# Attention score pipeline: separate ring depths for fp32 and fp16 weights, deeper score lead, and relocated scratch views

A Trainium2 kernel in raw Bass, reviewed for correctness before it was run.

## The reference

~~~python
import numpy as np
import jax
import jax.numpy as jnp
def _softmax(x, axis=-1):
    return jax.nn.softmax(x, axis=axis)
def _gelu(x):
    return jax.nn.gelu(x, approximate=True)
def _silu(x):
    return jax.nn.silu(x)
def _sigmoid(x):
    return jax.nn.sigmoid(x)
def _layernorm(x, axis=-1, eps=1e-05):
    m = jnp.mean(x, axis=axis, keepdims=True)
    v = jnp.var(x, axis=axis, keepdims=True)
    return (x - m) / jnp.sqrt(v + eps)
def _scatter_add(tgt, idx, src, axis=0):
    return tgt.at[idx].add(src)
def _segment_sum(src, seg, n):
    return jax.ops.segment_sum(src, seg, n)
kernel_name = 'mk_adaln_d1_jaxref_r8_fa9763'
def setup_inputs(seed: int=0):
    np.random.seed(seed)
    _w = jnp.asarray
    def _L0_attn_setup():
        import jax, jax.numpy as jnp
        import numpy as np
        import math
        B, S, DM, H, F = (2, 256, 128, 16, 192)
        DH = F // 3
        MAX_BIAS = 8.0
        def _get_slopes(n):
            def pow2(n):
                start = 2.0 ** (-2.0 ** (-(math.log2(n) - 3)))
                return [start * start ** i for i in range(n)]
            if math.log2(n).is_integer():
                return pow2(n)
            cp2 = 2 ** math.floor(math.log2(n))
            return pow2(cp2) + _get_slopes(2 * cp2)[0::2][:n - cp2]
        def _rope_sin_cos(seq_len, dim):
            inv_freq = 1.0 / 10000.0 ** (jnp.arange(0, dim, 2, dtype=jnp.float32) / dim)
            freqs = jnp.outer(jnp.arange(seq_len, dtype=jnp.float32), inv_freq)
            sin = jnp.concatenate([jnp.sin(freqs), jnp.sin(freqs)], axis=-1)
            cos = jnp.concatenate([jnp.cos(freqs), jnp.cos(freqs)], axis=-1)
            return (sin, cos)
        def _rotate_half(x):
            x1, x2 = jnp.split(x, 2, axis=-1)
            return jnp.concatenate([-x2, x1], axis=-1)
        key = jax.random.key(seed)
        kx, kq, ko = jax.random.split(key, 3)
        x = jax.random.normal(kx, (B, S, DM), dtype=jnp.float32)
        w_qkv = jax.random.normal(kq, (DM, H, F), dtype=jnp.float32) * (1.0 / math.sqrt(DM))
        b_qkv = jnp.zeros((H, F), dtype=jnp.float32)
        w_out = jax.random.normal(ko, (H, DH, DM), dtype=jnp.float32) * (1.0 / math.sqrt(H * DH))
        b_out = jnp.zeros((DM,), dtype=jnp.float32)
        return {'x': x, 'w_qkv': w_qkv, 'b_qkv': b_qkv, 'w_out': w_out, 'b_out': b_out}
    _L0_attn_in = _L0_attn_setup()
    def _L0_ffn_setup():
        import jax, jax.numpy as jnp
        import numpy as np
        B, S, D, H, E = (4, 256, 128, 512, 8)
        THRESHOLD = 0.5
        key = jax.random.key(seed)
        ks = jax.random.split(key, 7)
        s_in = 1.0 / np.sqrt(D)
        s_h = 1.0 / np.sqrt(H)
        return {'x': jax.random.normal(ks[0], (B, S, D), dtype=jnp.float32), 'Wg': jax.random.uniform(ks[1], (D, E), jnp.float32, -s_in, s_in), 'bg': jax.random.uniform(ks[2], (E,), jnp.float32, -s_in, s_in), 'W1': jax.random.uniform(ks[3], (E, D, H), jnp.float32, -s_in, s_in), 'b1': jax.random.uniform(ks[4], (E, H), jnp.float32, -s_in, s_in), 'W2': jax.random.uniform(ks[5], (E, H, D), jnp.float32, -s_h, s_h), 'b2': jax.random.uniform(ks[6], (E, D), jnp.float32, -s_h, s_h)}
    _L0_ffn_in = _L0_ffn_setup()
    _L0_c = _w((lambda *s: np.random.randn(*s).astype(np.float32) * 0.05)(1, 128))
    _L0_wmod = _w((lambda *s: np.random.randn(*s).astype(np.float32) * 0.05)(128, 6 * 128) * 128 ** (-0.5))
    _d = {'L0_attn_x': _L0_attn_in['x'], 'L0_attn_w_qkv': _L0_attn_in['w_qkv'], 'L0_attn_b_qkv': _L0_attn_in['b_qkv'], 'L0_attn_w_out': _L0_attn_in['w_out'], 'L0_attn_b_out': _L0_attn_in['b_out'], 'L0_ffn_Wg': _L0_ffn_in['Wg'], 'L0_ffn_bg': _L0_ffn_in['bg'], 'L0_ffn_W1': _L0_ffn_in['W1'], 'L0_ffn_b1': _L0_ffn_in['b1'], 'L0_ffn_W2': _L0_ffn_in['W2'], 'L0_ffn_b2': _L0_ffn_in['b2'], 'L0_c': _L0_c, 'L0_wmod': _L0_wmod}
    _x0 = _d['L0_attn_x']
    _d['L0_attn_x'] = jax.random.normal(jax.random.fold_in(jax.random.key(seed), 1), (1, 2048, 128), dtype=_x0.dtype)
    del _x0
    return _d
def reference(L0_attn_x, L0_attn_w_qkv, L0_attn_b_qkv, L0_attn_w_out, L0_attn_b_out, L0_ffn_Wg, L0_ffn_bg, L0_ffn_W1, L0_ffn_b1, L0_ffn_W2, L0_ffn_b2, L0_c, L0_wmod):
    def _L0_attn_ref(x, w_qkv, b_qkv, w_out, b_out):
        import jax, jax.numpy as jnp
        import numpy as np
        import math
        B, S, DM, H, F = (2, 256, 128, 16, 192)
        DH = F // 3
        MAX_BIAS = 8.0
        def _get_slopes(n):
            def pow2(n):
                start = 2.0 ** (-2.0 ** (-(math.log2(n) - 3)))
                return [start * start ** i for i in range(n)]
            if math.log2(n).is_integer():
                return pow2(n)
            cp2 = 2 ** math.floor(math.log2(n))
            return pow2(cp2) + _get_slopes(2 * cp2)[0::2][:n - cp2]
        def _rope_sin_cos(seq_len, dim):
            inv_freq = 1.0 / 10000.0 ** (jnp.arange(0, dim, 2, dtype=jnp.float32) / dim)
            freqs = jnp.outer(jnp.arange(seq_len, dtype=jnp.float32), inv_freq)
            sin = jnp.concatenate([jnp.sin(freqs), jnp.sin(freqs)], axis=-1)
            cos = jnp.concatenate([jnp.cos(freqs), jnp.cos(freqs)], axis=-1)
            return (sin, cos)
        def _rotate_half(x):
            x1, x2 = jnp.split(x, 2, axis=-1)
            return jnp.concatenate([-x2, x1], axis=-1)
        b, s, dm = x.shape
        h, f = (w_qkv.shape[1], w_qkv.shape[2])
        dh = f // 3
        qkv = jnp.einsum('bsd,dhf->bshf', x, w_qkv) + b_qkv
        q, k, v = jnp.split(qkv, 3, axis=-1)
        sin, cos = _rope_sin_cos(s, dh)
        sin, cos = (sin[:, None, :], cos[:, None, :])
        q = q * cos + _rotate_half(q) * sin
        k = k * cos + _rotate_half(k) * sin
        q = q.transpose(0, 2, 1, 3)
        k = k.transpose(0, 2, 1, 3)
        v = v.transpose(0, 2, 1, 3)
        scores = jnp.einsum('bhqd,bhkd->bhqk', q, k) / jnp.sqrt(jnp.float32(f))
        slopes = jnp.asarray(_get_slopes(h), dtype=jnp.float32)
        pos = jnp.arange(s, dtype=jnp.float32)
        rel = pos[None, :] - pos[:, None]
        rel = jnp.where(rel > 0, 0.0, rel)
        alibi = rel[None, :, :] * slopes[:, None, None] * MAX_BIAS
        scores = scores + alibi[None]
        causal = jnp.tril(jnp.ones((s, s), dtype=jnp.float32))
        scores = jnp.where(causal == 0, -1000000000.0, scores)
        weights = jax.nn.softmax(scores, axis=-1)
        attn = jnp.einsum('bhqk,bhkd->bhqd', weights, v).transpose(0, 2, 1, 3)
        return jnp.einsum('bshd,hdm->bsm', attn, w_out) + b_out
    def _L0_ffn_ref(x, Wg, bg, W1, b1, W2, b2):
        import jax, jax.numpy as jnp
        import numpy as np
        B, S, D, H, E = (4, 256, 128, 512, 8)
        THRESHOLD = 0.5
        b, s, d = x.shape
        x_flat = x.reshape(-1, d)
        probs = jax.nn.sigmoid(x_flat @ Wg + bg)
        mask = (probs > THRESHOLD).astype(x_flat.dtype)
        weights = probs * mask
        h = jax.nn.relu(jnp.einsum('td,edh->eth', x_flat, W1) + b1[:, None, :])
        expert_out = jnp.einsum('eth,ehd->etd', h, W2) + b2[:, None, :]
        combined = jnp.einsum('te,etd->td', weights, expert_out)
        return combined.reshape(b, s, d)
    x = L0_attn_x
    mod = (_silu(L0_c) @ L0_wmod).reshape(L0_c.shape[0], 6, 1, -1)
    sa, ca, ga, sb, cb, gb = (mod[:, 0], mod[:, 1], mod[:, 2], mod[:, 3], mod[:, 4], mod[:, 5])
    ga = (2 * (ga >= 0) - 1) * jnp.maximum(jnp.abs(ga), 0.25)
    gb = (2 * (gb >= 0) - 1) * jnp.maximum(jnp.abs(gb), 0.25)
    h = _layernorm(x, axis=-1) * (1 + ca) + sa
    x = x + ga * _L0_attn_ref(h, L0_attn_w_qkv, L0_attn_b_qkv, L0_attn_w_out, L0_attn_b_out)
    h = _layernorm(x, axis=-1) * (1 + cb) + sb
    x = x + gb * _L0_ffn_ref(h, L0_ffn_Wg, L0_ffn_bg, L0_ffn_W1, L0_ffn_b1, L0_ffn_W2, L0_ffn_b2)
    return x
_drawn_inputs = setup_inputs
def setup_inputs(seed=0):
    import zlib
    import numpy as np
    out = dict(_drawn_inputs(seed))
    spreads = {'L0_attn_b_qkv': (0.0, 0.303), 'L0_attn_b_out': (0.0, 0.328)}
    factors = {'L0_ffn_bg': 4.637, 'L0_ffn_b1': 8.0, 'L0_ffn_b2': 7.133}
    for name, (base, spread) in spreads.items():
        noise = np.random.default_rng([zlib.crc32(name.encode()), seed]).standard_normal(out[name].shape)
        drawn = base * np.exp(spread * noise) if base else spread * noise
        out[name] = jnp.asarray(drawn.astype(out[name].dtype))
    for name, factor in factors.items():
        out[name] = (out[name] * factor).astype(out[name].dtype)
    return out
~~~

## The kernel before

This version passed the check below.

Parts that the change does not touch are left out, as marked.

~~~python
import math
from contextlib import ExitStack
import concourse.bass as bass
from concourse import mybir
F32 = mybir.dt.float32
F32R = mybir.dt.float32r
BF16 = mybir.dt.bfloat16
F16 = mybir.dt.float16
ALU = mybir.AluOpType
ACT = mybir.ActivationFunctionType
AX = mybir.AxisListType
P = 128
T = 2048
D = 128
H = 16
DH = 64
NT = T // P
TB = 512
NB = T // TB
TPB = TB // P
E = 8
HID = 512
HC = HID // P
EPS = 1e-5
QKW = 256
NEXT = 4
KA = DH + NEXT
KM = KA + 1
VW = DH + 1
NP = 6
LOW_LEAD = 1
LEAD = 3
SHIFT = math.log(32.0)
CREDIT = 64
STEPS = []
for _b in range(NB):
    for _kt in range(TPB * (_b + 1)):
        _d = max(0, _kt - TPB * _b)
        STEPS.append((_b, _kt, TB * _b + P * _d, TB - P * _d))
NS = len(STEPS)
BLOCK_END = [max(n for n, s in enumerate(STEPS) if s[0] == b) + 1 for b in range(NB)]
CHUNKS = []
for _qt in range(NT):
    for _k0 in range(0, P * (_qt + 1), TB):
        _n = min(TB, P * (_qt + 1) - _k0)
        CHUNKS.append((_qt, _k0, _n, _k0 + _n == P * (_qt + 1)))
NC = len(CHUNKS)
PROJ_AT = [1, 5, 8, 11]
TO_ROPE, TO_SUM, TO_HIGH, TO_LOW = 1, 2, 4, 5
SPLIT_AT = 20
MAX_FROM, MAX_TO = 9, 31
FINAL_AT = MAX_TO
LOW_BY = [int(j % 2 == 1 if j < 12 else j < MAX_TO) for j in range(NS)]
LOW_DONE = [LOW_BY[:_j + 1].count(LOW_BY[_j]) for _j in range(NS)]
LOW_ALL = [LOW_BY.count(0), LOW_BY.count(1)]
CHUNKS_AT = [[] for _ in range(NS)]
for _c in range(NC):
    CHUNKS_AT[MAX_FROM + _c * (MAX_TO - MAX_FROM) // NC].append(_c)
class Head:
    def __init__(self, pair, par):
        self.pair, self.par = pair, par
    def plus(self, n):
        k = self.par + n
        return Head(self.pair + k // 2, k % 2)
    def count(self, per, k):
        return self.pair * (2 * per) + (self.par * per + k + CREDIT)
    def turns(self, per):
        return self.pair * per + (per + CREDIT)
def wait(engine, semaphore, value):
    if not isinstance(value, int) or value > CREDIT:
        engine.wait_ge(semaphore, value)
def build(nc, x, c_col, wmod, cossin, ext, consts, wqk, bqk, wv, bv, wout, bout,
          wg, bg, w1, b1, w2, b2, out):
    ctx = ExitStack()
    with ctx:
        def sb(name, shape, dt):
            return ctx.enter_context(nc.sbuf_tensor(name, shape, dt))
        def ps(name):
            return ctx.enter_context(nc.psum_tensor(name, [P, 2, TB], F32))
        def sem(name):
            return ctx.enter_context(nc.semaphore(name))
        v_dram = nc.dram_tensor("v_scratch", [H, P, NT, 2, DH], F16).ap()
        att_dram = nc.dram_tensor("att_scratch", [T, H * DH], F32).ap()
        ext_dram = nc.dram_tensor("alibi_scratch", [H, 2, NEXT, T], F32R).ap()
        wt_dram = nc.dram_tensor("router_scratch", [E, T], F32).ap()
        psS, psM, psV, psJ = ps("psS"), ps("psM"), ps("psV"), ps("psJ")
        xt = sb("xt", [P, NT, D], F32)
        hTh = sb("hTh", [P, T], F32R)
        hTl = sb("hTl", [P, T], F32R)
        Kx = sb("Kx", [P, 2, T], F32R)
        Qx = sb("Qx", [P, 2, T], F32R)
        Kl = sb("Kl", [P, 2, T], F32R)
        Ql = sb("Ql", [P, 2, T], F32R)
        qk_parts = [sb("qk_parts_0", [P, 2, T], F32R), sb("qk_parts_1", [P, 2, T], F32R)]
        qk = sb("qk", [P, T], F32)
        rope_sin = sb("rope_sin", [P, 2, TB], F32)
        prob = sb("prob", [P, NP, TB], F32)
        cs = sb("cs", [P, 2, T], F32)
        wf = sb("wf", [P, 2, QKW], F32)
        wh = sb("wh", [P, 2, QKW], F32R)
        wl = sb("wl", [P, 2, QKW], F32R)
        bqk_sb = sb("bqk_sb", [P, 2, H], F32)
        v16 = sb("v16", [P, 2, NT, 2 * VW], F16)
        prob_hi = sb("prob_hi", [P, NP, TB], F16)
        prob_lo = sb("prob_lo", [P, NP, TB], F16)
        vscale = sb("vscale", [P, 4], F32)
        att = sb("att", [P, 2, NT, DH], F32)
        eye = sb("eye", [P, P], F32)
        eye16 = sb("eye16", [P, P], BF16)
        maskq = sb("maskq", [P, P], BF16)
        maskk = sb("maskk", [P, P], BF16)
        ones = sb("ones", [P, P], F32)
        mxp = sb("mxp", [P, NT, NB], F32)
        mx = sb("mx", [P, NT], F32)
        negm = sb("negm", [NT, P], F32R)
        rden = sb("rden", [P, TPB], F32)
        ccol = sb("ccol", [P, 4], F32)
        modc = sb("modc", [P, 8], F32)
        ga = sb("ga", [P, D], F32)
        stats = sb("stats", [P, NT, 6], F32)
        mv = sb("mv", [P, NT, 2], F32)
        rstd = sb("rstd", [P, NT], F32)
        brow = sb("brow", [1, 2, D], F32)
        bvc = sb("bvc", [P, 8], F32)
        wg_sb = sb("wg_sb", [P, E], F32)
        bg_sb = sb("bg_sb", [E, 2], F32)
        b1_sb = sb("b1_sb", [P, E * HC], F32)
        b2_sb = sb("b2_sb", [E, D], F32)
        wo_hi = sb("wo_hi", [P, 8 * D], F32R)
        wo_lo = sb("wo_lo", [P, 8 * D], F32R)
        qk_hi, qk_lo = qk_parts[0][:, 0, :], qk_parts[0][:, 1, :]
        stage = qk_parts[1][:].rearrange("p a b -> p (a b)").bitcast(F32)
        gtmp = prob[:, 4, 0:2 * D].rearrange("p (a b) -> p a b", b=D)
        x2 = prob[:, 5, 0:2 * D].rearrange("p (a b) -> p a b", b=D)
        xn2 = prob[:, 5, 2 * D:4 * D].rearrange("p (a b) -> p a b", b=D)
        masks = prob[:, 5, 0:2 * P].rearrange("p (a b) -> p a b", b=P)
        wo_f = stage[:, 0:8 * D]
        w_mod = prob[:, 0:2, :].rearrange("p a b -> p (a b)")[:, 0:6 * D]
        wv_f = att[:, 0, :, :].rearrange("p a b -> p (a b)")
        wv_abs = att[:, 1, :, :].rearrange("p a b -> p (a b)")
        k1h, k1l = (a[:].rearrange("p a b -> p (a b)") for a in (Kx, Qx))
        k2h, k2l = (a[:].rearrange("p a b -> p (a b)") for a in (Kl, Ql))
        w1_f = cs[:].rearrange("p a b -> p (a b)")
        w2_f = stage
        router = qk[0:E, :]
        h2 = prob[:, 0:NB, :].rearrange("p a b -> p (a b)")
        spread = [stage, cs[:].rearrange("p a b -> p (a b)")]
        acc, ctmp = rope_sin[:, 0, :], rope_sin[:, 1, :]
        gacc = att[:, 0, :, :].rearrange("p a b -> p (a b)")[:, 0:TB]
        s_ld = sem("setup_loaded")
        s_ld_tab = sem("tables_loaded")
        s_alibi = sem("alibi_rows_rounded")
        s_alibi_st = sem("alibi_rows_stored")
        s_ld_w1 = sem("expert_weights_1_loaded")
        s_ld_w2 = sem("expert_weights_2_loaded")
        s_v0 = sem("vector_setup_step")
        s_a0 = sem("scalar_setup_step")
        s_p0 = sem("tensor_setup_step")
        s_vproj = sem("value_tile_projected")
        s_vcopy_a = sem("value_tile_copied_by_scalar")
        s_vcopy_v = sem("value_tile_copied_by_vector")
        s_vst = [sem("value_tile_stored_0"), sem("value_tile_stored_1")]
        s_w = [sem("qk_weights_loaded_0"), sem("qk_weights_loaded_1")]
        s_v = [sem("values_loaded_0"), sem("values_loaded_1")]
        s_kx = [sem("high_operands_placed_0"), sem("high_operands_placed_1")]
        s_kq = [sem("low_operands_placed_0"), sem("low_operands_placed_1")]
        s_mrow = [sem("max_row_placed_0"), sem("max_row_placed_1")]
        s_att_st = [sem("attention_stored_0"), sem("attention_stored_1")]
        s_wh = sem("qk_weights_high")
        s_wl = sem("qk_weights_low")
        s_proj = sem("block_projected")
        s_rope = sem("rope_terms")
        s_qk = sem("rope_sum")
        s_hi = sem("qk_high_part")
        s_lo = sem("qk_low_part")
        s_mm = sem("max_chunk_scored")
        s_red = sem("max_chunk_reduced")
        s_m = sem("row_maxima")
        s_mt = sem("row_maxima_turned")
        s_neg = sem("row_maxima_negated")
        s_sc = sem("step_scored")
        s_exp = sem("step_exponentiated")
        s_pl = [sem("step_low_by_vector"), sem("step_low_by_gpsimd")]
        s_pv = sem("step_weighted")
        s_rden = sem("row_sums_inverted")
        s_att = sem("block_normalised")
        looped = [*s_w, *s_v, *s_kx, *s_kq, *s_mrow, *s_att_st, s_wh, s_wl, s_proj, s_rope, s_qk, s_hi, s_lo, s_mm, s_red, s_m, s_mt,
                  s_neg, s_sc, s_exp, *s_pl, s_pv, s_rden, s_att]
        s_at = [sem("attention_tile_loaded_0"), sem("attention_tile_loaded_1")]
        s_atT = sem("attention_tile_turned")
        s_ah = sem("attention_tile_high")
        s_al = sem("attention_tile_low")
        s_y = sem("tile_projected")
        s_x2 = sem("second_norm_step")
        s_xT = sem("normalised_tile_turned")
        s_sq = sem("tile_deviation")
        s_h2 = sem("modulated_tile")
        s_h2h = sem("modulated_block_high")
        s_h2l = sem("modulated_block_low")
        looped += [*s_at, s_atT, s_ah, s_al, s_y, s_x2, s_sq, s_xT, s_h2]
        s_z = sem("router_scored")
        s_ez = sem("router_exp")
        s_r = sem("router_step")
        s_wt_st = sem("router_weights_stored")
        s_wb = [sem("router_weights_spread_0"), sem("router_weights_spread_1")]
        s_fw = sem("expert_weights_split")
        s_fwh = sem("expert_weights_high")
        s_u = sem("hidden_scored")
        s_hf = sem("hidden_relu")
        s_hh = sem("hidden_high")
        s_hl = sem("hidden_low")
        s_dn = sem("hidden_consumed")
        s_o = sem("expert_biases")
        s_c = sem("expert_combined")
        s_yt = sem("output_turned")
        s_out = sem("output_tile")
        s_st = sem("output_stored")
        looped += [*s_wb, s_dn, s_u, s_hf, s_hh, s_hl, s_o, s_c, s_yt, s_out]
        block = ctx.enter_context(nc.Block())
        mark = {}
        ALL = {name: count * H + CREDIT for name, count in
               (("sc", NS), ("exp", NS), ("lo", NB), ("hi", NB), ("rope", 2 * NB), ("att", NB), ("neg", 1), ("pv", NS))}
        def slots(engine, slot):
            slot(Head(-1, 0), False, False, True)
            slot(Head(-1, 1), False, True, True)
            with engine.Fori(0, H // 2 - 1) as pair:
                slot(Head(pair, 0), True, True, True)
                slot(Head(pair, 1), True, True, True)
            slot(Head(H // 2 - 1, 0), True, True, False)
            slot(Head(H // 2 - 1, 1), True, False, False)
        def tiles(engine, step):
            step(Head(0, 0), True, False, False)
            step(Head(0, 1), True, True, False)
            with engine.Fori(1, NT // 2) as pair:
                step(Head(pair, 0), True, True, True)
                step(Head(pair, 1), True, True, True)
            step(Head(NT // 2, 0), False, True, True)
            step(Head(NT // 2, 1), False, False, True)
        def index(h):
            return h.pair * 2 + h.par
        def weights_low(engine, h, j):
            w = STEPS[j][3]
            wait(engine, s_exp, h.count(NS, j + 1))
            wait(engine, s_pv, h.count(NS, j + 1 - NP))
            engine.tensor_tensor(prob_lo[:, j % NP, 0:w], prob[:, j % NP, 0:w], prob_hi[:, j % NP, 0:w],
                                 ALU.subtract).then_inc(s_pl[LOW_BY[j]], 1)
        def hidden(buf, i):
            return buf[:, (i % 4) * TB:(i % 4 + 1) * TB]
        setup_loads = [
            (xt[:], x.rearrange("(n p) d -> p n d", p=P)), (ccol[:, 0:1], c_col), (w_mod, wmod),
            (eye[:], consts[:, 0, :]), (masks, consts[:, 1:3, :]), (wv_f, wv), (wo_f, wout), (bvc[:], bv), (brow[:, 0, :], bout),
            (bqk_sb[:], bqk), (wg_sb[:], wg), (bg_sb[:, 0:1], bg), (b1_sb[:], b1), (b2_sb[:], b2)]
        table_loads = [(stage[:, T:2 * T], ext.rearrange("h s r t -> (h s r) t")), (cs[:], cossin)]
        @block.vector
        def _(dve):
            n = [0]
            def link(ins, name=None):
                n[0] += 1
                ins.then_inc(s_v0, 1)
                dve.wait_ge(s_v0, n[0])
                if name:
                    mark[name] = n[0]
            link(dve.memset(ones[:], 1.0))
            link(dve.memset(mxp[:], -3.0e38))
            link(dve.memset(v16[:], 1.0))
            for par in range(2):
                link(dve.memset(Kx[64:96, par, :].bitcast(F32), 1.0), "ones")
            dve.wait_ge(s_ld, 16 * len(setup_loads))
            link(dve.tensor_copy(eye16[:], eye[:]))
            link(dve.tensor_copy(maskq[:], masks[:, 0, :]))
            link(dve.tensor_copy(maskk[:], masks[:, 1, :]))
            dve.wait_ge(s_a0, 1)
            link(dve.tensor_scalar(ccol[:, 2:3], ccol[:, 1:2], 1.0, None, ALU.add))
            link(dve.reciprocal(ccol[:, 3:4], ccol[:, 2:3]))
            link(dve.tensor_tensor(ccol[:, 1:2], ccol[:, 0:1], ccol[:, 3:4], ALU.mult))
            link(dve.tensor_scalar(gtmp[:, 0, :], ones[:], ccol[:, 1:2], None, ALU.mult), "silu")
            for t in range(NT):
                dve.bn_stats(stats[:, t, :], xt[:, t, :]).then_inc(s_v0, 1)
            n[0] += NT
            dve.wait_ge(s_v0, n[0])
            for t in range(NT):
                dve.bn_aggr(mv[:, t, :], stats[:, t, :]).then_inc(s_v0, 1)
            n[0] += NT
            dve.wait_ge(s_v0, n[0])
            link(dve.tensor_scalar(rstd[:], mv[:, :, 1], EPS, None, ALU.add), "var")
            dve.wait_ge(s_a0, 2)
            link(dve.reciprocal(rstd[:], rstd[:]))
            for t in range(NT):
                dve.tensor_scalar(qk[:, t * D:(t + 1) * D], xt[:, t, :], mv[:, t, 0:1], rstd[:, t:t + 1],
                                  ALU.subtract, ALU.mult).then_inc(s_v0, 1)
                n[0] += 1
                mark["xn", t] = n[0]
            dve.wait_ge(s_p0, 1)
            link(dve.tensor_copy(modc[:, 0:6], psJ[:, 0, 0:6]))
            link(dve.tensor_scalar(modc[:, 1:2], modc[:, 1:2], 1.0, None, ALU.add))
            link(dve.tensor_scalar(modc[:, 4:5], modc[:, 4:5], 1.0, None, ALU.add))
            link(dve.tensor_copy(ga[:], psJ[:, 1, 0:D]), "mod")
            for g, sg, mg in ((ga[:], gtmp[:, 0, :], gtmp[:, 1, :]),
                              (modc[:, 5:6], ccol[:, 2:3], ccol[:, 3:4])):
                link(dve.tensor_scalar(sg, g, 0.0, 2.0, ALU.is_ge, ALU.mult))
                link(dve.tensor_scalar(sg, sg, -1.0, None, ALU.add))
                link(dve.tensor_tensor(mg, g, sg, ALU.mult))
                link(dve.scalar_tensor_tensor(g, mg, 0.25, sg, ALU.max, ALU.mult))
            link(dve.tensor_scalar(bg_sb[:, 1:2], bg_sb[:, 0:1], -1.0, None, ALU.mult), "bg")
            for b in range(NB):
                dve.wait_ge(s_p0, 2 + b)
                if b >= 2:
                    dve.wait_ge(s_a0, b + 1)
                link(dve.tensor_scalar(rope_sin[:, b % 2, :], psS[:, b % 2, :], modc[:, 1:2], modc[:, 0:1],
                                       ALU.mult, ALU.add), ("hT", b))
                dve.wait_ge(s_a0, 3 + b)
# ... lines 312 to 318 left out
            link(dve.scalar_tensor_tensor(bound, bound, math.sqrt(D), ccol[:, 3:4], ALU.mult, ALU.add))
            link(dve.tensor_scalar(gtmp[:, 0, :], ones[:], bound, None, ALU.mult))
            link(dve.scalar_tensor_tensor(wv_abs, wv_f, -1.0, wv_f, ALU.mult, ALU.max), "bound")
            dve.wait_ge(s_p0, 6)
# ... lines 323 to 332 left out
            for t in range(NT):
                k = t % 2
                dve.wait_ge(s_vcopy_a, t + 1)
                if t >= 2:
                    dve.wait_ge(s_vst[k], 32 * (t // 2))
                dve.scalar_tensor_tensor(prob_lo[:, 2 * k:2 * k + 2, :], (psV if k else psM)[:],
                                         vscale[:, 2:3], prob_hi[:, 2 * k:2 * k + 2, :], ALU.mult,
                                         ALU.subtract).then_inc(s_vcopy_v, 1)
            dve.wait_ge(s_ld_tab, 16 * len(table_loads))
# ... lines 342 to 365 left out
            def normalise(h, b):
                wait(dve, s_pv, h.count(NS, BLOCK_END[b]))
                wait(dve, s_att, h.count(NB, b))
                vals = psV[:, b % 2, 0:TPB * VW].rearrange("p (t w) -> p t w", w=VW)
# ... lines 370 to 376 left out
            def slot(h, attend, maximum, project):
                for j in range(NS):
                    if attend and j + LOW_LEAD < NS and LOW_BY[j + LOW_LEAD] == 0:
                        weights_low(dve, h, j + LOW_LEAD)
                    if attend and j - 1 in BLOCK_END:
                        normalise(h, BLOCK_END.index(j - 1))
                    if project and j - TO_ROPE in PROJ_AT:
                        rope(h.plus(2), PROJ_AT.index(j - TO_ROPE))
                    if maximum:
                        for c in CHUNKS_AT[j]:
                            reduce_chunk(h.plus(1), c)
                        if j == FINAL_AT:
                            maxima(h.plus(1))
                if maximum and LOW_LEAD:
                    weights_low(dve, h.plus(1), 0)
                if attend:
                    normalise(h, NB - 1)
            slots(dve, slot)
            def low_tile(t):
# ... lines 396 to 398 left out
                dve.tensor_tensor(qk_lo[:, k * 1024:(k + 1) * 1024],
                                  (psM if k else psS)[:].rearrange("p a b -> p (a b)"),
                                  qk_hi[:, k * 1024:(k + 1) * 1024], ALU.subtract).then_inc(s_al, 1)
            def norm_tile(t):
# ... lines 403 to 410 left out
                xcur = xt[:, bass.ds(index(t), 1), :].rearrange("p a b -> p (a b)")
                then(dve.tensor_tensor(gtmp[:, k, :], psV[:, k, 0:D], ga[:], ALU.mult))
                then(dve.tensor_tensor(x2[:, k, :], gtmp[:, k, :], xcur, ALU.add))
                then(dve.bn_stats(stats[:, k, :], x2[:, k, :]))
                then(dve.tensor_scalar(xcur, x2[:, k, :], 1.0, None, ALU.mult), False)
                then(dve.bn_aggr(mv[:, k, :], stats[:, k, :]))
                then(dve.tensor_scalar(rstd[:, k:k + 1], mv[:, k, 1:2], EPS, None, ALU.add))
                wait(dve, s_sq, t.count(1, 1))
                then(dve.reciprocal(rstd[:, k:k + 1], rstd[:, k:k + 1]))
                wait(dve, s_xT, t.count(1, -1))
                dve.tensor_scalar(xn2[:, k, :], x2[:, k, :], mv[:, k, 0:1], rstd[:, k:k + 1],
                                  ALU.subtract, ALU.mult).then_inc(s_x2, 1)
            def modulate_tile(t):
# ... lines 424 to 443 left out
            def hidden_low(tb, i):
                wait(dve, s_hf, tb.count(E * HC, i + 1))
                wait(dve, s_hh, tb.count(E * HC, i + 1))
                wait(dve, s_dn, tb.count(E * HC, i - 3))
                dve.tensor_tensor(hidden(qk_lo, i), prob[:, i % 4, :], hidden(qk_hi, i),
                                  ALU.subtract).then_inc(s_hl, 1)
            def combine(tb, e):
                wait(dve, s_dn, tb.count(E * HC, HC * (e + 1)))
                wait(dve, s_c, tb.count(2 * E + 2, 2 * e + 1))
                dve.tensor_tensor(ctmp, psV[:, (e + 1) % 2, :], spread[tb.par][:, e * TB:(e + 1) * TB],
                                  ALU.mult).then_inc(s_c, 1)
                wait(dve, s_c, tb.count(2 * E + 2, 2 * e + 2))
                dve.tensor_tensor(acc, acc, ctmp, ALU.add).then_inc(s_c, 1)
            with dve.Fori(0, NB // 2) as pair:
                for k in range(2):
                    tb = Head(pair, k)
                    wait(dve, s_o, tb.count(1, 1))
                    wait(dve, s_c, tb.count(2 * E + 2, 0))
                    dve.tensor_copy(acc, psV[:, 0, :]).then_inc(s_c, 1)
                    for i in range(E * HC):
                        hidden_low(tb, i)
                        if i == 6:
                            wait(dve, s_wb[k], tb.turns(16))
                        if i >= 6 and (i - 6) % HC == 0:
                            combine(tb, (i - 6) // HC)
                    combine(tb, E - 1)
                    wait(dve, s_c, tb.count(2 * E + 2, 2 * E + 1))
                    wait(dve, s_yt, tb.count(1, 0))
                    dve.tensor_scalar(gacc, acc, modc[:, 5:6], None, ALU.mult).then_inc(s_c, 1)
                    wait(dve, s_yt, tb.count(1, 1))
                    xb = xt[:, bass.ds(index(tb) * TPB, TPB), :].rearrange("p a b -> p (a b)")
                    dve.tensor_tensor(xb, psJ[:, k, :], xb, ALU.add).then_inc(s_out, 1)
        @block.scalar
        def _(act):
            act.wait_ge(s_ld, 16 * len(setup_loads))
            act.activation(ccol[:, 1:2], ccol[:, 0:1], ACT.Exp, scale=-1.0).then_inc(s_a0, 1)
            act.wait_ge(s_ld_tab, 16 * len(table_loads))
            act.copy(Kl[:, 0, :], stage[:, T:2 * T]).then_inc(s_alibi, 1)
            act.wait_ge(s_v0, mark["var"])
            act.activation(rstd[:], rstd[:], ACT.Sqrt).then_inc(s_a0, 1)
            for b in range(NB):
                act.wait_ge(s_v0, mark["hT", b])
                act.copy(hTh[:, b * TB:(b + 1) * TB], rope_sin[:, b % 2, :]).then_inc(s_a0, 1)
            act.copy(qk_hi[:, 0:H * DH], wv_f).then_inc(s_a0, 1)
            act.wait_ge(s_v0, mark["wout"])
            act.copy(wo_hi[:], wo_f).then_inc(s_a0, 1)
            for t in range(NT):
                act.wait_ge(s_vproj, t + 1)
                k = t % 2
                if t >= 2:
                    act.wait_ge(s_vst[k], 32 * (t // 2))
                act.activation(prob_hi[:, 2 * k:2 * k + 2, :], (psV if k else psM)[:], ACT.Copy,
                               scale=vscale[:, 2:3]).then_inc(s_vcopy_a, 1)
            for par in range(2):
                act.wait_ge(s_vst[par], 32 * NT // 2)
            def weights_high(g):
                wait(act, s_w[g.par], g.turns(16))
                wait(act, s_proj, g.count(NB, -NB))
                act.copy(wh[:, g.par, :], wf[:, g.par, :]).then_inc(s_wh, 1)
            def high(g, b):
                t = slice(b * TB, (b + 1) * TB)
                wait(act, s_qk, g.count(NB, b + 1))
                if b == 0:
                    wait(act, s_kx[g.par], g.plus(-2).turns(64))
                    wait(act, s_kq[g.par], g.plus(-2).turns(64))
                act.copy(qk_parts[g.par][:, 0, t], qk[:, t]).then_inc(s_hi, 1)
            def exponentiate(h, j):
                w = STEPS[j][3]
                wait(act, s_sc, h.count(NS, j + 1))
                wait(act, s_pv, h.count(NS, j + 1 - NP))
                act.activation(prob[:, j % NP, 0:w], psS[:, j % 2, 0:w], ACT.Exp)
                act.activation(prob_hi[:, j % NP, 0:w], psS[:, j % 2, 0:w], ACT.Exp).then_inc(s_exp, 1)
            def slot(h, attend, maximum, project):
                for j in range(NS):
                    if attend:
                        exponentiate(h, j)
                    if project and j == SPLIT_AT:
                        weights_high(h.plus(3))
                    if project and j - TO_HIGH in PROJ_AT:
                        high(h.plus(2), PROJ_AT.index(j - TO_HIGH))
            weights_high(Head(0, 0))
            slots(act, slot)
            act.wait_ge(s_sc, ALL["sc"])
            act.wait_ge(s_ld_w1, 16)
            act.copy(k1h, w1_f).then_inc(s_fwh, 1)
            act.wait_ge(s_ld_w2, 16)
            act.copy(k2h, w2_f).then_inc(s_fwh, 1)
            def tile_step(t, turn, project, modulate):
                if turn:
                    k = t.par
                    wait(act, s_atT, t.count(1, 1))
                    wait(act, s_y, t.count(1, -1))
                    act.copy(qk_hi[:, k * 1024:(k + 1) * 1024],
                             (psM if k else psS)[:].rearrange("p a b -> p (a b)")).then_inc(s_ah, 1)
                if project:
                    n = t.plus(-1)
                    wait(act, s_x2, n.count(8, 6))
                    act.activation(rstd[:, n.par:n.par + 1], rstd[:, n.par:n.par + 1],
                                   ACT.Sqrt).then_inc(s_sq, 1)
            tiles(act, tile_step)
            act.wait_ge(s_h2, NT + CREDIT)
            for b in range(NB):
                act.copy(hTh[:, b * TB:(b + 1) * TB], h2[:, b * TB:(b + 1) * TB]).then_inc(s_h2h, 1)
                act.wait_ge(s_z, b + 1)
                act.activation(router[:, b * TB:(b + 1) * TB], psJ[0:E, b % 2, :], ACT.Exp,
                               bias=bg_sb[:, 1:2], scale=-1.0).then_inc(s_ez, 1)
            with act.Fori(0, NB // 2) as pair:
                for k in range(2):
                    tb = Head(pair, k)
                    for i in range(E * HC):
                        u = (psS, psM)[i % 4 // 2][:, i % 2, :]
                        wait(act, s_u, tb.count(E * HC, i + 1))
                        wait(act, s_hl, tb.count(E * HC, i - 3))
                        act.activation(prob[:, i % 4, :], u, ACT.Relu,
                                       bias=b1_sb[:, i:i + 1]).then_inc(s_hf, 1)
                        wait(act, s_dn, tb.count(E * HC, i - 3))
                        act.activation(hidden(qk_hi, i), u, ACT.Relu,
                                       bias=b1_sb[:, i:i + 1]).then_inc(s_hh, 1)
        @block.gpsimd
        def _(pool):
            pool.wait_ge(s_vproj, NT)
            def projection_weights_low(g):
                wait(pool, s_wh, g.count(1, 1))
                wait(pool, s_w[g.par], g.turns(16))
                wait(pool, s_proj, g.count(NB, -NB))
                pool.tensor_tensor(wl[:, g.par, :], wf[:, g.par, :], wh[:, g.par, :],
                                   ALU.subtract).then_inc(s_wl, 1)
            def sum_block(g, b):
                t = slice(b * TB, (b + 1) * TB)
                wait(pool, s_rope, g.count(2 * NB, 2 * b + 2))
                pool.tensor_tensor(qk[:, t], qk[:, t], rope_sin[:, b % 2, :], ALU.add).then_inc(s_qk, 1)
            def low_block(g, b):
                t = slice(b * TB, (b + 1) * TB)
# ... lines 577 to 581 left out
            def slot(h, attend, maximum, project):
                for j in range(NS):
                    if attend and LOW_BY[j]:
                        weights_low(pool, h, j)
                    if project and j == SPLIT_AT:
# ... lines 587 to 604 left out
        def _(pe):
            pe.wait_ge(s_ld, 16 * len(setup_loads))
            pe.wait_ge(s_v0, mark["silu"])
            for k in range(6):
                pe.matmul(psJ[:, 0, k:k + 1], w_mod[:, k * D:(k + 1) * D], ccol[:, 1:2],
                          start=(k == 0), stop=True, skip_group_check=True)
            pe.matmul(psJ[:, 1, 0:D], gtmp[:, 0, :], w_mod[:, 2 * D:3 * D],
                      start=True, stop=True).then_inc(s_p0, 1)
            for b in range(NB):
                if b >= 2:
                    pe.wait_ge(s_v0, mark["hT", b - 2])
                for t in range(TPB * b, TPB * (b + 1)):
                    pe.wait_ge(s_v0, mark["xn", t])
                    mm = pe.transpose(psS[:, b % 2, (t % TPB) * P:(t % TPB + 1) * P],
                                      qk[:, t * P:(t + 1) * P], eye[:])
                mm.then_inc(s_p0, 1)
            pe.wait_ge(s_v0, mark["bound"])
            for c in range(2):
                mm = pe.matmul(psM[:, c, :], gtmp[:, 0, :], wv_abs[:, c * TB:(c + 1) * TB],
                               start=True, stop=True)
            mm.then_inc(s_p0, 1)
# ... lines 626 to 630 left out
            for t in range(NT):
# ... lines 632 to 635 left out
                for c in range(2):
                    cc = slice(c * TB, (c + 1) * TB)
                    o = (psV if t % 2 else psM)[:, c, :]
                    pe.matmul(o, hTh[:, tt], qk_hi[:, cc], start=True, stop=False)
                    pe.matmul(o, hTh[:, tt], qk_lo[:, cc], start=False, stop=False)
# ... lines 641 to 672 left out
            def score(h, j, place_next=False):
                b, kt, q0, w = STEPS[j]
                k = slice(kt * P, (kt + 1) * P)
                if j == 0:
                    wait(pe, s_kq[h.par], h.turns(64))
                    wait(pe, s_mrow[h.par], h.turns(16))
                if j == NS - 1 and place_next:
                    wait(pe, s_lo, h.plus(2).count(NB, NB))
                wait(pe, s_exp, h.count(NS, j - 1))
                o = psS[:, j % 2, 0:w]
                pe.matmul(o, Kx[0:KM, h.par, k], Qx[0:KM, h.par, q0:q0 + w], start=True, stop=False)
                if kt >= TPB * b:
                    pe.matmul(psS[:, j % 2, 0:P], eye16[:], maskk[:], start=False, stop=False,
                              skip_group_check=True)
                mm = pe.matmul(o, Kl[:, h.par, k], Ql[:, h.par, q0:q0 + w], start=False, stop=True)
                mm.then_inc(s_sc, 1)
            def weigh(h, j):
# ... lines 690 to 692 left out
                if kt == 0:
                    wait(pe, s_att, h.count(NB, b - 1))
                wait(pe, s_pl[LOW_BY[j]], h.count(LOW_ALL[LOW_BY[j]], LOW_DONE[j]))
                first = (q0 - b * TB) // P
                for t in range(first, TPB):
                    c = slice((t - first) * P, (t - first + 1) * P)
                    hi, lo = prob_hi[:, j % NP, c], prob_lo[:, j % NP, c]
                    v = v16[:, h.par, kt, :]
                    o = psV[:, b % 2, t * VW:(t + 1) * VW]
# ... lines 702 to 708 left out
            def slot(h, attend, maximum, project_):
                for j in range(NS):
                    if attend:
                        if j + LEAD < NS:
                            score(h, j + LEAD, project_)
                        elif maximum:
                            score(h.plus(1), j + LEAD - NS)
                    if project_ and j in PROJ_AT:
                        project(h.plus(2), PROJ_AT.index(j))
# ... lines 718 to 725 left out
                if maximum and not attend:
                    for j in range(LEAD):
                        score(h.plus(1), j)
            slots(pe, slot)
# ... lines 730 to 732 left out
            def turn_tile(t):
# ... lines 734 to 736 left out
                for c in range(8):
                    mm = pe.transpose((psM if k else psS)[:, c // 4, (c % 4) * P:(c % 4 + 1) * P],
                                      qk[:, k * 1024 + c * P:k * 1024 + (c + 1) * P], eye[:])
                mm.then_inc(s_atT, 1)
# ... lines 741 to 753 left out
            def turn_norm(t):
                wait(pe, s_x2, t.count(8, 8))
                wait(pe, s_h2, t.count(1, -1))
                pe.transpose(psJ[:, t.par, 0:P], xn2[:, t.par, :], eye[:]).then_inc(s_xT, 1)
            def tile_step(t, turn, project_, modulate):
                if turn:
# ... lines 760 to 776 left out
            def hidden_scores(tb, i):
                t = bass.ds(index(tb) * TB, TB)
                w = slice(i * P, (i + 1) * P)
                o = (psS, psM)[i % 4 // 2][:, i % 2, :]
                wait(pe, s_hh, tb.count(E * HC, i - 3))
                pe.matmul(o, k1h[:, w], hTh[:, t], start=True, stop=False)
                pe.matmul(o, k1l[:, w], hTh[:, t], start=False, stop=False)
                pe.matmul(o, k1h[:, w], hTl[:, t], start=False, stop=True).then_inc(s_u, 1)
            def expert_out(tb, i):
# ... lines 786 to 788 left out
                if c == 0:
                    wait(pe, s_c, tb.count(2 * E + 2, -4 if e == 0 else 1 if e == 1 else 2 * e - 2))
                wait(pe, s_hl, tb.count(E * HC, i + 1))
                pe.matmul(o, k2h[:, w], hidden(qk_hi, i), start=(c == 0), stop=False)
# ... lines 793 to 813 left out
        def _(sp):
            def fixed(value):
                return value if isinstance(value, int) else sp.snap(value)
            for s in looped:
                sp.sem_inc(s, CREDIT)
# ... lines 819 to 825 left out
            for t in range(NT):
                sp.wait_ge(s_vcopy_a, t + 1)
                sp.wait_ge(s_vcopy_v, t + 1)
                k = t % 2
                for part, tile in enumerate((prob_hi, prob_lo)):
                    sp.dma_start(v_dram[:, :, t, part, :].rearrange("h p d -> p h d"),
                                 tile[:, 2 * k:2 * k + 2, :].rearrange("p a (h d) -> p (a h) d", d=DH)
# ... lines 833 to 842 left out
            def load_values(g):
                n = fixed(index(g))
                wait(sp, s_pv, g.count(NS, -NS))
                for part in range(2):
                    sp.dma_start(v16[:, g.par, :, part * VW:part * VW + DH],
                                 v_dram[bass.ds(n, 1), :, :, part, :].rearrange("a p t d -> p (a t) d")
                                 ).then_inc(s_v[g.par], 16)
            def place(g, attend):
                k = g.par
                n = fixed(index(g))
                if attend:
                    wait(sp, s_sc, g.count(NS, -NS))
                else:
                    wait(sp, s_lo, g.count(NB, NB))
                for rows, side in ((Kx, 0), (Qx, 1)):
# ... lines 858 to 918 left out
def kernel(**inputs):
# ... lines 920 to 961 left out
    args = {k[3:]: nc.dram_tensor(k, v.shape, mybir.dt.from_np(v.dtype), kind="ExternalInput").ap()
            for k, v in arrays.items()}
    args["out"] = nc.dram_tensor("out", (T, D), F32, kind="ExternalOutput").ap()
# ... lines 965 to 968 left out
~~~

## The change

The change lets TensorE run further ahead of the weighting step by deepening the fp16 `prob_hi`/`prob_lo` rings to eight slots and raising `LEAD` to 5. The fp32 `prob` ring shrinks to `NF = 4`, because its contents are needed only until the low part has been subtracted, so total SBUF stays the same. ScalarE gains a wait on the low-part semaphores before it reuses an fp32 slot, and VectorE computes each low part in its own step (`LOW_LEAD = 0`). The scratch views that lived in `prob` slots 4 and 5 move into an fp32 view of `prob_hi` slots 4 to 7.

~~~diff
--- before.py
+++ after.py
@@ -26,11 +26,12 @@
 NEXT = 4
 KA = DH + NEXT
 KM = KA + 1
 VW = DH + 1
-NP = 6
-LOW_LEAD = 1
-LEAD = 3
+NF = 4
+NP = 8
+LOW_LEAD = 0
+LEAD = 5
 SHIFT = math.log(32.0)
 CREDIT = 64
 STEPS = []
 for _b in range(NB):
@@ -93,9 +94,9 @@
         Ql = sb("Ql", [P, 2, T], F32R)
         qk_parts = [sb("qk_parts_0", [P, 2, T], F32R), sb("qk_parts_1", [P, 2, T], F32R)]
         qk = sb("qk", [P, T], F32)
         rope_sin = sb("rope_sin", [P, 2, TB], F32)
-        prob = sb("prob", [P, NP, TB], F32)
+        prob = sb("prob", [P, NF, TB], F32)
         cs = sb("cs", [P, 2, T], F32)
         wf = sb("wf", [P, 2, QKW], F32)
         wh = sb("wh", [P, 2, QKW], F32R)
         wl = sb("wl", [P, 2, QKW], F32R)
@@ -129,12 +130,13 @@
         wo_hi = sb("wo_hi", [P, 8 * D], F32R)
         wo_lo = sb("wo_lo", [P, 8 * D], F32R)
         qk_hi, qk_lo = qk_parts[0][:, 0, :], qk_parts[0][:, 1, :]
         stage = qk_parts[1][:].rearrange("p a b -> p (a b)").bitcast(F32)
-        gtmp = prob[:, 4, 0:2 * D].rearrange("p (a b) -> p a b", b=D)
-        x2 = prob[:, 5, 0:2 * D].rearrange("p (a b) -> p a b", b=D)
-        xn2 = prob[:, 5, 2 * D:4 * D].rearrange("p (a b) -> p a b", b=D)
-        masks = prob[:, 5, 0:2 * P].rearrange("p (a b) -> p a b", b=P)
+        short = prob_hi[:, 4:8, :].rearrange("p a b -> p (a b)").bitcast(F32)
+        gtmp = short[:, 0:2 * D].rearrange("p (a b) -> p a b", b=D)
+        x2 = short[:, 2 * D:4 * D].rearrange("p (a b) -> p a b", b=D)
+        xn2 = short[:, 4 * D:6 * D].rearrange("p (a b) -> p a b", b=D)
+        masks = short[:, 2 * P:4 * P].rearrange("p (a b) -> p a b", b=P)
         wo_f = stage[:, 0:8 * D]
         w_mod = prob[:, 0:2, :].rearrange("p a b -> p (a b)")[:, 0:6 * D]
         wv_f = att[:, 0, :, :].rearrange("p a b -> p (a b)")
         wv_abs = att[:, 1, :, :].rearrange("p a b -> p (a b)")
@@ -241,9 +243,9 @@
         def weights_low(engine, h, j):
             w = STEPS[j][3]
             wait(engine, s_exp, h.count(NS, j + 1))
             wait(engine, s_pv, h.count(NS, j + 1 - NP))
-            engine.tensor_tensor(prob_lo[:, j % NP, 0:w], prob[:, j % NP, 0:w], prob_hi[:, j % NP, 0:w],
+            engine.tensor_tensor(prob_lo[:, j % NP, 0:w], prob[:, j % NF, 0:w], prob_hi[:, j % NP, 0:w],
                                  ALU.subtract).then_inc(s_pl[LOW_BY[j]], 1)
         def hidden(buf, i):
             return buf[:, (i % 4) * TB:(i % 4 + 1) * TB]
         setup_loads = [
@@ -510,9 +512,11 @@
             def exponentiate(h, j):
                 w = STEPS[j][3]
                 wait(act, s_sc, h.count(NS, j + 1))
                 wait(act, s_pv, h.count(NS, j + 1 - NP))
-                act.activation(prob[:, j % NP, 0:w], psS[:, j % 2, 0:w], ACT.Exp)
+                g, i = (h, j - NF) if j >= NF else (h.plus(-1), j - NF + NS)
+                wait(act, s_pl[LOW_BY[i]], g.count(LOW_ALL[LOW_BY[i]], LOW_DONE[i]))
+                act.activation(prob[:, j % NF, 0:w], psS[:, j % 2, 0:w], ACT.Exp)
                 act.activation(prob_hi[:, j % NP, 0:w], psS[:, j % 2, 0:w], ACT.Exp).then_inc(s_exp, 1)
             def slot(h, attend, maximum, project):
                 for j in range(NS):
                     if attend:
~~~

## The check

The check is the build for the chip, then a run in the instruction-level simulator with its race detector on. The run must end, and the outputs must be finite and agree with the reference within bounds. The ways it can end:

A. it passes
B. a data race: two accesses to the same memory (SBUF, PSUM or DRAM) that nothing orders, a PSUM bank conflict among them
C. a semaphore race: a wait that different increments can meet, or an increment or clear that is not ordered with a wait and can change what the wait sees
D. deadlock or hang: instructions wait on each other for ever, whether the build finds the cycle, the simulator stops, or the run times out
E. NaN or inf turns up in an output or on the way
F. wrong values: finite, but they differ from the reference by more than the check allows
G. a read of memory that was never written or still holds another tile's data, or an access out of bounds
H. the build refuses the kernel: no space, an operand or instruction that the hardware rules do not allow, or a check of the builder such as low-precision accumulation
I. the chip stops the program with an error

## The review, before the run

**fp32 ring reuse (highest risk).** `exponentiate(j)` writes `prob[:, j % NF]`, last read by low part j-4.
- `s_pv` at j+1-8 no longer covers that read, so the new `wait(act, s_pl[LOW_BY[i]], ...)` must.
- `LOW_BY` gives VectorE 0, 2, …, 10 and 31..39, which is 15 steps. GpSimd gets 25, so `LOW_ALL = [15, 25]`.
- Each semaphore has one incrementing engine after the credit, in step order, so `LOW_DONE[i]` names exactly low part i.
- For j < 4, i is 36..39 of the previous head. At head 0 the value is 64-15+12 = 61 up to 64, met by the credit.
- `h.plus(-1)` makes `pair - 1` equal -1 on the first trip. The full expression is still 61 or more, so only odd register lowering could hurt.

**Ring wrap.** NS = 4+8+12+16 = 40, divisible by 4 and 8, so slots line up across heads. `prob_hi`/`prob_lo` slot j%8 was last read by weigh j-8, which `s_pv` at j-7 covers. That weigh itself waited for low part j-8.

**psS.** It has two banks. `score(j)` still waits for exp j-2 at any lead.

**Deadlock.**
- PE trip k begins with score k+5, which needs exp k+3. That needs low part k-1 and weigh k-5. Both precede weigh k.
- VectorE reaches low k-1 after its trip k-2: inside the trips normalise needs weigh at most k-4 (the tail `normalise(h, NB - 1)`, ahead of low 0 of the next head, needs weigh 39, which at k = 1 is weigh k-2), rope needs the projection of PE trip k-3, and reductions need chunks of PE trip k-2. All are already issued.
- ScalarE must first finish `high` at trip k+2. That needs the GpSimd sum of trip k, the rope of trip k-1 and the projection of trip k-2. For `PROJ_AT` this is k = 3, 7, 10, 13, and it closes each time.
- GpSimd's `low_block` needs only the ScalarE trip just before it.

**Head boundary.**
- Score 0 of the next head moves from PE trip 37 to 35. It needs the max row, which VectorE starts at trip 31, and exp 38, which needs low 34.
- Score 39 with its `s_lo` wait moves to trip 34; those low blocks finish at GpSimd trip 16. `place` waits on that score, so the relative order is kept.
- The prologue's score 4 needs exp 2, which needs no real low part.

**Least trusted place.** `maxima` at VectorE trip 31 must include the negation, since no other visible engine code does it. VectorE therefore stalls there until PE turns the maxima, in lines not shown.
- With `LOW_LEAD = 0`, low 31 is done before the stall but low 32 is not. Previously low 32 was done.
- A turn at PE trip 31, on either side of weigh 31, is safe: score 36 needs exp 34, which needs low 30 on GpSimd.
- Trip 32 before its weigh is also safe; trip 32 after its weigh, or any later trip, would hang.
- The only constant available is `FINAL_AT` = 31, so safe is much the likelier reading.

**Relocated views.** `short` has 4·512 fp16 = 1024 fp32 columns.
- `gtmp` takes slot 4, `masks` and `x2` slot 5, `xn2` slot 6.
- Value staging uses `2 * k:2 * k + 2`, slots 0..3 only, so setup scratch is not overwritten.
- `masks` is copied out in setup, long before `x2` is written.
- Later `gtmp`/`x2` writes follow PE's tile projection, behind every weigh.
- Expert code uses `prob[:, i % 4, :]` and `h2` uses 0:4, both within four slots.
- The view needs a bitcast from 2 to 4 bytes; the run is contiguous and the offset even, so it should be accepted.

**SBUF.** 12+6+6 KiB becomes 8+8+8 KiB per partition, unchanged.

**Lead 0 on VectorE.** The tail call is guarded by `LOW_LEAD`, and step 0 is done at j = 0. Nothing is doubled or lost.

**Numerics.** The same operations run on the same values.

Chances: A 81%, B 3%, C 1%, D 8%, E 0.5%, F 1.5%, G 1%, H 3.5%, I 0.5%.

Forecast: A.

## The result

The version passed the check.

## An earlier try

An earlier version of this change failed with a data race:

~~~text
RaceCondition: Single-core race (core 0)
WRITE(prob) without proper synchronization with prior op READ(prob) which is DVE instruction #239, but this WRITE is only synchronized with DVE instructions through #237.
Prior Instruction I-733 : DVE TensorTensor wait:S[step_weighted]>=R[DVE_tmp_730] out=[dt.float16@prob_lo_set:[[3072, 128], [1, 512]]] in=[dt.float32@prob_set:[[3072, 128], [1, 512]], dt.float16@prob_hi_set:[[3072, 128], [1, 512]]] op=AluOpType.subtract  update:S[step_low_by_vector]++1
Current Instruction I-2439 : ACT Activation wait:S[step_weighted]>=R[Activation_tmp_2399] out=[dt.float32@prob_set:[[3072, 128], [1, 512]]] in=[dt.float32@psS_set:[[1024, 128], [1, 512]], 0, 1, 0] func=ActivationFunctionType.Exp 
~~~

From that version to this one:

~~~diff
--- before.py
+++ after.py
@@ -21,19 +21,20 @@
 E = 8
 HID = 512
 HC = HID // P
 EPS = 1e-5
 QKW = 256
 NEXT = 4
 KA = DH + NEXT
 KM = KA + 1
 VW = DH + 1
-NP = 6
+NF = 4
+NP = 8
 LOW_LEAD = 0
 LEAD = 5
 SHIFT = math.log(32.0)
 CREDIT = 64
 STEPS = []
 for _b in range(NB):
     for _kt in range(TPB * (_b + 1)):
         _d = max(0, _kt - TPB * _b)
         STEPS.append((_b, _kt, TB * _b + P * _d, TB - P * _d))
@@ -88,19 +89,19 @@
         hTh = sb("hTh", [P, T], F32R)
         hTl = sb("hTl", [P, T], F32R)
         Kx = sb("Kx", [P, 2, T], F32R)
         Qx = sb("Qx", [P, 2, T], F32R)
         Kl = sb("Kl", [P, 2, T], F32R)
         Ql = sb("Ql", [P, 2, T], F32R)
         qk_parts = [sb("qk_parts_0", [P, 2, T], F32R), sb("qk_parts_1", [P, 2, T], F32R)]
         qk = sb("qk", [P, T], F32)
         rope_sin = sb("rope_sin", [P, 2, TB], F32)
-        prob = sb("prob", [P, NP, TB], F32)
+        prob = sb("prob", [P, NF, TB], F32)
         cs = sb("cs", [P, 2, T], F32)
         wf = sb("wf", [P, 2, QKW], F32)
         wh = sb("wh", [P, 2, QKW], F32R)
         wl = sb("wl", [P, 2, QKW], F32R)
         bqk_sb = sb("bqk_sb", [P, 2, H], F32)
         v16 = sb("v16", [P, 2, NT, 2 * VW], F16)
         prob_hi = sb("prob_hi", [P, NP, TB], F16)
         prob_lo = sb("prob_lo", [P, NP, TB], F16)
         vscale = sb("vscale", [P, 4], F32)
@@ -124,22 +125,23 @@
         bvc = sb("bvc", [P, 8], F32)
         wg_sb = sb("wg_sb", [P, E], F32)
         bg_sb = sb("bg_sb", [E, 2], F32)
         b1_sb = sb("b1_sb", [P, E * HC], F32)
         b2_sb = sb("b2_sb", [E, D], F32)
         wo_hi = sb("wo_hi", [P, 8 * D], F32R)
         wo_lo = sb("wo_lo", [P, 8 * D], F32R)
         qk_hi, qk_lo = qk_parts[0][:, 0, :], qk_parts[0][:, 1, :]
         stage = qk_parts[1][:].rearrange("p a b -> p (a b)").bitcast(F32)
-        gtmp = prob[:, 4, 0:2 * D].rearrange("p (a b) -> p a b", b=D)
-        x2 = prob[:, 5, 0:2 * D].rearrange("p (a b) -> p a b", b=D)
-        xn2 = prob[:, 5, 2 * D:4 * D].rearrange("p (a b) -> p a b", b=D)
-        masks = prob[:, 5, 0:2 * P].rearrange("p (a b) -> p a b", b=P)
+        short = prob_hi[:, 4:8, :].rearrange("p a b -> p (a b)").bitcast(F32)
+        gtmp = short[:, 0:2 * D].rearrange("p (a b) -> p a b", b=D)
+        x2 = short[:, 2 * D:4 * D].rearrange("p (a b) -> p a b", b=D)
+        xn2 = short[:, 4 * D:6 * D].rearrange("p (a b) -> p a b", b=D)
+        masks = short[:, 2 * P:4 * P].rearrange("p (a b) -> p a b", b=P)
         wo_f = stage[:, 0:8 * D]
         w_mod = prob[:, 0:2, :].rearrange("p a b -> p (a b)")[:, 0:6 * D]
         wv_f = att[:, 0, :, :].rearrange("p a b -> p (a b)")
         wv_abs = att[:, 1, :, :].rearrange("p a b -> p (a b)")
         k1h, k1l = (a[:].rearrange("p a b -> p (a b)") for a in (Kx, Qx))
         k2h, k2l = (a[:].rearrange("p a b -> p (a b)") for a in (Kl, Ql))
         w1_f = cs[:].rearrange("p a b -> p (a b)")
         w2_f = stage
         router = qk[0:E, :]
@@ -236,19 +238,19 @@
                 step(Head(pair, 1), True, True, True)
             step(Head(NT // 2, 0), False, True, True)
             step(Head(NT // 2, 1), False, False, True)
         def index(h):
             return h.pair * 2 + h.par
         def weights_low(engine, h, j):
             w = STEPS[j][3]
             wait(engine, s_exp, h.count(NS, j + 1))
             wait(engine, s_pv, h.count(NS, j + 1 - NP))
-            engine.tensor_tensor(prob_lo[:, j % NP, 0:w], prob[:, j % NP, 0:w], prob_hi[:, j % NP, 0:w],
+            engine.tensor_tensor(prob_lo[:, j % NP, 0:w], prob[:, j % NF, 0:w], prob_hi[:, j % NP, 0:w],
                                  ALU.subtract).then_inc(s_pl[LOW_BY[j]], 1)
         def hidden(buf, i):
             return buf[:, (i % 4) * TB:(i % 4 + 1) * TB]
         setup_loads = [
             (xt[:], x.rearrange("(n p) d -> p n d", p=P)), (ccol[:, 0:1], c_col), (w_mod, wmod),
             (eye[:], consts[:, 0, :]), (masks, consts[:, 1:3, :]), (wv_f, wv), (wo_f, wout), (bvc[:], bv), (brow[:, 0, :], bout),
             (bqk_sb[:], bqk), (wg_sb[:], wg), (bg_sb[:, 0:1], bg), (b1_sb[:], b1), (b2_sb[:], b2)]
         table_loads = [(stage[:, T:2 * T], ext.rearrange("h s r t -> (h s r) t")), (cs[:], cossin)]
         @block.vector
@@ -505,19 +507,21 @@
                 wait(act, s_qk, g.count(NB, b + 1))
                 if b == 0:
                     wait(act, s_kx[g.par], g.plus(-2).turns(64))
                     wait(act, s_kq[g.par], g.plus(-2).turns(64))
                 act.copy(qk_parts[g.par][:, 0, t], qk[:, t]).then_inc(s_hi, 1)
             def exponentiate(h, j):
                 w = STEPS[j][3]
                 wait(act, s_sc, h.count(NS, j + 1))
                 wait(act, s_pv, h.count(NS, j + 1 - NP))
-                act.activation(prob[:, j % NP, 0:w], psS[:, j % 2, 0:w], ACT.Exp)
+                g, i = (h, j - NF) if j >= NF else (h.plus(-1), j - NF + NS)
+                wait(act, s_pl[LOW_BY[i]], g.count(LOW_ALL[LOW_BY[i]], LOW_DONE[i]))
+                act.activation(prob[:, j % NF, 0:w], psS[:, j % 2, 0:w], ACT.Exp)
                 act.activation(prob_hi[:, j % NP, 0:w], psS[:, j % 2, 0:w], ACT.Exp).then_inc(s_exp, 1)
             def slot(h, attend, maximum, project):
                 for j in range(NS):
                     if attend:
                         exponentiate(h, j)
                     if project and j == SPLIT_AT:
                         weights_high(h.plus(3))
                     if project and j - TO_HIGH in PROJ_AT:
                         high(h.plus(2), PROJ_AT.index(j - TO_HIGH))
~~~

## Which parts matter

Each of these was run through the same check:

- the change without its part at lines 97 to 97 (from `prob = sb("prob", [P, NP, TB], F32)`) of the kernel before: was refused by the build ("AssertionError: ran out of SBUF while allocating tensor wo_hi (dt.float32r[128, 1024]); need 4096B, have 128B (base=229216, top=229344) /   line 969, in kernel: build(nc, **args) /   line 130, in build: wo_hi = sb("wo_hi", [P, 8 * D], F32R)")
- the change without its part at lines 514 to 514 (from `act.activation(prob[:, j % NP, 0:w], psS[:, j % 2, 0:w], ACT.Exp)`) of the kernel before: was refused by the build ("IndexError: index 4 for dimension 1 is out of range [0, 4) for [128, 4, 512]. Note bass does not support negative indexing. /   line 527, in _: slots(act, slot) /   line 229, in slots: slot(Head(pair, 0), True, True, True)")

## Why

**What the earlier try shows.** It had `LEAD = 5` and `LOW_LEAD = 0`, but a single depth `NP = 6`. The tool reports an ACT `WRITE(prob)` against an earlier DVE `READ(prob)`, with the DVE read at #239 and the write ordered only after #237.

The count fits the head boundary. There are 40 steps, and 40 % 6 = 4. Step 0 of a head writes slot 0, which step 36 of the previous head used last. `wait(act, s_pv, h.count(NS, j + 1 - NP))` at j = 0 asks for -5, that is, steps through 34, two short of step 36.

- Steps 0 and 36 are both 512 wide, as printed, and `LOW_BY[36]` is VectorE.
- On trips 34 to 36 VectorE issues only its low parts, so #237 and #239 fit low 34 and low 36.
- The slot's start offset is not printed, so slot 0 is inferred.

The kernel before had the same misfit. With `LEAD = 3`, the next head's score 0 comes at PE trip 37, behind weigh 36 in PE order, if weigh j closes trip j (those lines are left out). That order hid the short wait. With `LEAD = 5` score 0 moves to trip 35, behind weigh 34 only.

**fp16 rings now.** 40 % 8 = 0. Step 0 asks for -7, steps through 32, and step 32 is the last user of slot 0. Weigh 32 itself waited for low 32 through `wait(pe, s_pl[LOW_BY[j]], ...)`. At a depth that does not divide 40, this wait names the wrong step at the head boundary.

**fp32 ring now.** With four slots, `prob` is last read by low j-4, while `s_pv` reaches only weigh j-8. PE order adds weigh j-6 at most. The new line closes the gap: `wait(act, s_pl[LOW_BY[i]], g.count(LOW_ALL[LOW_BY[i]], LOW_DONE[i]))`. After the credit each semaphore is raised by one engine, 15 times per head by VectorE and 25 by GpSimd, in step order, so the count names low part i. For j < 4 it moves to steps 36 to 39 of `h.plus(-1)`. At head 0 that gives 61 to 64, met by the credit of 64.

**Room.** Leaving `prob` at `NP` slots makes the build refuse for lack of SBUF: `wo_hi` needs 4096 B and has 128 B. Four slots fewer free 8192 B. `wo_hi` and `wo_lo` then fit with 128 B left, if nothing is allocated after them. A fifth fp32 slot would not fit.

**Index.** Leaving the exponential at `j % NP` makes the build refuse with index 4 out of range [0, 4).

**Relocated views.** `short` covers `prob_hi` slots 4 to 7. Value staging uses slots 0 to 3. The passing run shows that the bitcast builds and that setup and the second norm do not collide there.

**No deadlock.** The new ScalarE wait makes PE's score k+5 depend, through exp k+3, on low k-1, which weigh k-1, ahead of that score in PE order if weigh j closes trip j, already waits for. The run ended, so the stall of VectorE at `maxima`, whose PE side is not shown, also resolves.

**Not settled.** Removing the exponential's part took out the new wait and the `% NF` index together, and the build stopped at the index. A version that lacks only the wait is not run; by the counts above it would race. `NP = 8` with a full-depth `prob` does not fit, and a six-slot ring with a corrected wait is not run.

## On a chip

Agreement with the reference on a chip is open: by the Trainium skill's page "ScalarE: Activation LUTs", `Exp` is evaluated from a table and measured up to 165 ULP off. Nothing shown gives a chip run, the check's bounds or a timing, so whether the deeper lead gains speed is open too.

## The review in hindsight

The forecast was right. Two steps decided it. That NS is 40, "divisible by 4 and 8, so slots line up across heads", is the property that the six-slot earlier try lacked. The working of the new `s_pl` wait, with `LOW_ALL = [15, 25]` and values 61 to 64 at head 0, closed the fp32 ring both within a head and across the boundary.

The place it trusted least, the stall at `maxima`, turned out harmless. It rested on lines left out, and the review stated the safe and unsafe positions before calling safe the likelier. The SBUF sum, 24 KiB before and after, agrees with the build's refusal when `prob` keeps eight slots. No real flaw shows.

## What to carry to other kernels

When a lead or prefetch distance grows, recount every slot-reuse wait at the loop boundary. If the slot index restarts with each outer trip and the ring depth does not divide the number of steps in it, "step minus depth" names the wrong last user there, and program order on another engine may have been hiding it, as the earlier try's race shows by count. When one ring is split into two depths, find the last reader of each ring separately and check that a wait reaches it; a wait sized for the deeper ring says too little about the shallower one. Check the space as well: here the full-depth fp32 ring was refused by the build.
